# A change to a kernel

A Trainium2 kernel in raw Bass. Each change is traced through the code before it is run; then its result is given, and at the end why.

## The inputs

From the reference program:

~~~python
kernel_name = 'mk_sandwich_d1_jaxref_r4_83e46d'
_drawn_inputs = setup_inputs
def setup_inputs(seed: int=0):
    np.random.seed(seed)
    _w = jnp.asarray
    def _L0_attn_setup():
        import jax, jax.numpy as jnp
        import numpy as np
        D_MODEL = 256
        NUM_HEADS = 16
        HEAD_DIM = D_MODEL // NUM_HEADS
        key = jax.random.key(seed)
        ks = jax.random.split(key, 5)
        B, S = (1, 1024)
        scale = 0.02
        return {'x': jax.random.normal(ks[0], (B, S, D_MODEL), dtype=jnp.float32), 'w_q': jax.random.normal(ks[1], (D_MODEL, D_MODEL), dtype=jnp.float32) * scale, 'w_k': jax.random.normal(ks[2], (D_MODEL, D_MODEL), dtype=jnp.float32) * scale, 'w_v': jax.random.normal(ks[3], (D_MODEL, D_MODEL), dtype=jnp.float32) * scale, 'w_o': jax.random.normal(ks[4], (D_MODEL, D_MODEL), dtype=jnp.float32) * scale}
    _L0_attn_in = _L0_attn_setup()
    def _L0_ffn_setup():
        import jax, jax.numpy as jnp
        import numpy as np
        DIM = 256
        def _reference_tuple_inner(x, W_r, W_k, W_v, mu_r, mu_k):
            B, T, C = x.shape
            x_prev = jnp.concatenate([jnp.zeros((B, 1, C), x.dtype), x[:, :-1, :]], axis=1)
            xr = mu_r * x + (1.0 - mu_r) * x_prev
            xk = mu_k * x + (1.0 - mu_k) * x_prev
            r = jax.nn.sigmoid(jnp.einsum('btc,dc->btd', xr, W_r))
            k = jnp.einsum('btc,dc->btd', xk, W_k)
            k_act = jnp.square(jax.nn.relu(k))
            out = r * jnp.einsum('btc,dc->btd', k_act, W_v)
            new_state = x[:, -1, :]
            return (out, new_state)
        key = jax.random.key(seed)
        ks = jax.random.split(key, 6)
        B, T, C = (8, 512, DIM)
        x = jax.random.normal(ks[0], (B, T, C), dtype=jnp.float32)
        s = 1.0 / np.sqrt(C)
        W_r = jax.random.uniform(ks[1], (C, C), jnp.float32, -s, s)
        W_k = jax.random.uniform(ks[2], (C, C), jnp.float32, -s, s)
        W_v = jax.random.uniform(ks[3], (C, C), jnp.float32, -s, s)
        mu_r = jax.random.uniform(ks[4], (C,), jnp.float32)
        mu_k = jax.random.uniform(ks[5], (C,), jnp.float32)
        return {'x': x, 'W_r': W_r, 'W_k': W_k, 'W_v': W_v, 'mu_r': mu_r, 'mu_k': mu_k}
    _L0_ffn_in = _L0_ffn_setup()
    _d = {'L0_attn_x': _L0_attn_in['x'], 'L0_attn_w_q': _L0_attn_in['w_q'], 'L0_attn_w_k': _L0_attn_in['w_k'], 'L0_attn_w_v': _L0_attn_in['w_v'], 'L0_attn_w_o': _L0_attn_in['w_o'], 'L0_ffn_W_r': _L0_ffn_in['W_r'], 'L0_ffn_W_k': _L0_ffn_in['W_k'], 'L0_ffn_W_v': _L0_ffn_in['W_v'], 'L0_ffn_mu_r': _L0_ffn_in['mu_r'], 'L0_ffn_mu_k': _L0_ffn_in['mu_k']}
    _x0 = _d['L0_attn_x']
    _d['L0_attn_x'] = jax.random.normal(jax.random.fold_in(jax.random.key(seed), 1), (8, 1024, 256), dtype=_x0.dtype)
    del _x0
    return _d
def setup_inputs(seed=0):
    import zlib
    import numpy as np
    out = dict(_drawn_inputs(seed))
    spreads = {}
    factors = {}
    for name, (base, spread) in spreads.items():
        noise = np.random.default_rng([zlib.crc32(name.encode()), seed]).standard_normal(out[name].shape)
        drawn = base * np.exp(spread * noise) if base else spread * noise
        out[name] = jnp.asarray(drawn.astype(out[name].dtype))
    for name, factor in factors.items():
        out[name] = (out[name] * factor).astype(out[name].dtype)
    return out
~~~

## The kernel

This version passes the check below. Parts that the changes do not touch are left out, as marked.

~~~python
from contextlib import ExitStack
import concourse.bass as bass
import numpy as np
from concourse import mybir
F32 = mybir.dt.float32
F32R = mybir.dt.float32r
BF16 = mybir.dt.bfloat16
I32 = mybir.dt.int32
ALU = mybir.AluOpType
ACT = mybir.ActivationFunctionType
AX = mybir.AxisListType
B, S, D, H = 8, 1024, 256, 16
EPS = 1e-5
SCALE = 0.25
RANGE = 40.0
ONES2 = float(np.array([0x3F803F80], np.uint32).view(np.float32)[0])
Q_RUNS = ((0, 0, 3), (3, 0, 2), (5, 0, 1))
K_RUNS = ((0, 0, 2), (2, 0, 2), (4, 0, 1), (5, 2, 1))
W_NAMES = ("wq", "wk", "wv", "wo", "wkf", "wvf")
class Engine:
    def __init__(self, sem):
        self.sem, self.n, self.queue = sem, 0, []
    def op(self, fn, *waits):
        self.n += 1
        self.queue.append((fn, waits, self.sem, 1))
        return (self.sem, self.n)
    def last(self):
        return (self.sem, self.n)
    def quiet(self, fn, *waits):
        self.queue.append((fn, waits, None, 0))
    def dma(self, fn, counter, *waits):
        counter[1] += 16
        self.queue.append((fn, waits, counter[0], 16))
        return (counter[0], counter[1])
def sandwich_kernel(nc, x, wpack, consts, out):
    with ExitStack() as ctx:
        def sb(name, shape, dt=F32):
            return ctx.enter_context(nc.sbuf_tensor(name, shape, dt))
        def sem(name):
            return ctx.enter_context(nc.semaphore(name))
        WH = sb("WH", [128, 6, 2, 256], F32R)
        WL = sb("WL", [128, 6, 2, 256], F32R)
        WR = sb("WR", [128, 2, 256])
# ... lines 44 to 49 left out
        xB = [sb(f"xB{i}", [128, 4, 256]) for i in range(2)]
        xnT = [sb(f"xnT{i}", [128, 2, 1024], F32R) for i in range(2)]
        A = sb("A", [128, 1024])
        Bf = [sb(f"B{i}", [128, 1024], F32R) for i in range(2)]
        C = [sb(f"C{i}", [128, 1024], F32R) for i in range(2)]
        Z = sb("Z", [128, 2, 516])
        CC = sb("CC", [128, 4, 256])
        On = [sb(f"On{i}", [128, 512]) for i in range(2)]
        parts = [[sb(f"p{i}{j}", [128, 512], BF16) for j in range(3)] for i in range(2)]
        scratch = [sb(f"scratch{i}", [128, 512]) for i in range(3)]
        QS = [sb(f"QS{i}", [99, 4, 1024], BF16) for i in range(4)]
        KS = [sb(f"KS{i}", [99, 4, 1024], BF16) for i in range(4)]
        PT = [sb(f"PT{i}", [128, 4, 512]) for i in range(2)]
        V = [sb(f"V{i}", [128, 8, 16, 17]) for i in range(2)]
        st = sb("st", [128, 8, 6])
        mv = sb("mv", [128, 8, 2])
# ... lines 66 to 76 left out
        PS = [ctx.enter_context(nc.psum_tensor(f"S{i}", [128, 2, 512], F32)) for i in range(2)]
        PO = [ctx.enter_context(nc.psum_tensor(f"O{i}", [128, 512], F32)) for i in range(2)]
        PM = [ctx.enter_context(nc.psum_tensor(f"M{i}", [128, 512], F32)) for i in range(2)]
        pe, act, dve, pool = (Engine(sem(f"s_{n}")) for n in ("pe", "act", "dve", "pool"))
        sp = Engine(None)
        s_const = [sem("s_const"), 0]
        s_w = [sem("s_w"), 0]
        s_xa = [[sem(f"s_xa{i}"), 0] for i in range(2)]
        s_xb = [[sem(f"s_xb{i}"), 0] for i in range(2)]
        s_out = [[sem(f"s_out{i}"), 0] for i in range(2)]
        s_qk = [[sem(f"s_qk{i}"), 0] for i in range(4)]
        s_scr = [[sem(f"s_scr{i}"), 0] for i in range(2)]
        scr = nc.dram_tensor("scr", [2, 16, 3, 16, 1024], BF16, kind="Internal").ap()
        stored, scr_read = {}, {}
        g_pe, g_dve, g_sp = sem("g_pe"), sem("g_dve"), sem("g_sp")
        state = {"xA_read": None, "qk_read": None, "ln1": [None, None]}
        x_here = {}
        def load_xa(b):
            for g in range(2):
                x_here[b, g] = sp.dma(lambda e, g=g: e.dma_start(
                    xA[:, 4 * g:4 * g + 4, :], x[b, g * 512:g * 512 + 512, :].rearrange("(t p) c -> p t c", p=128)),
                    s_xa[g], state["xA_read"])
        load_xa(0)
        sp.dma(lambda e: e.dma_start(ident[:, :], consts[:, 0:128]), s_const)
        sp.dma(lambda e: e.dma_start(mask[:, :], consts[:, 128:256]), s_const)
        sp.dma(lambda e: e.dma_start(mu[:, :], wpack[:, 3584:3588]), s_const)
        c_here = sp.dma(lambda e: e.dma_start(WR[:, :, :].rearrange("p b c -> p (b c)"), wpack[:, 3072:3584]),
                        s_const)
        stage = [PT[0][:, :, :].rearrange("p a b -> p (a b)"), PT[1][:, :, :].rearrange("p a b -> p (a b)")]
        w_here = sp.dma(lambda e: e.dma_start(stage[0][:, 0:2048], wpack[:, 0:2048]), s_w)
        w_here = sp.dma(lambda e: e.dma_start(stage[1][:, 0:1024], wpack[:, 2048:3072]), s_w)
        pool.op(lambda e: e.memset(ones[:, :], 1.0))
        half_set = pool.op(lambda e: e.memset(half[:, :], -0.5))
        rows_set = {}
        def shift_rows(i):
            t = pool.op(lambda e: e.memset(KS[i][96:99, :, :].bitcast(F32), ONES2), pool.last())
            rows_set[i] = pool.op(lambda e: e.memset(QS[i][96:99, :, :].bitcast(F32), 0.0), t)
        for i in range(2):
            v_ones = dve.op(lambda e, i=i: e.memset(V[i][:, :, :, 16:17], 1.0))
        for i in range(2):
            po_set = dve.op(lambda e, i=i: e.memset(PO[i][:, :], 1.0))
        misc_free = [[], []]
        turn = [0]
        def misc():
            k = turn[0] % 2
            turn[0] += 1
            return k, PM[k], misc_free[k]
        scratch_free = [[], [], []]
        lent = [0]
        def borrow():
            k = lent[0] % 3
            lent[0] += 1
            return k, scratch[k], scratch_free[k]
        def products(o, lhs, rhs, c, first):
            for n, (i, j) in enumerate(((0, 0), (0, 1), (1, 0))):
                fn = lambda e, i=i, j=j, n=n: e.matmul(o, lhs(i), rhs(j), start=(c == 0 and n == 0),
                                                       stop=(c == 1 and n == 2))
                if c == 1 and n == 2:
                    return pe.op(fn)
                pe.quiet(fn, *(first if n == 0 else ()))
            return None
        def weight(name, c, cols=slice(0, 256)):
            n = W_NAMES.index(name)
            return lambda i: (WH, WL)[i][:, n, c, cols]
        v_ready = {}
        v_read = {}
        qk_ready = {}
        quad_done = {}
        part_read = [[], []]
        xnt_ready = {}
        def ln1(b):
            for g in range(2):
                ts = range(4 * g, 4 * g + 4)
                toks = [dve.op(lambda e, t=t: e.bn_stats(st[:, t, :], xA[:, t, :]), x_here[b, g]) for t in ts]
                for t, k in zip(ts, toks):
                    d = dve.op(lambda e, t=t: e.bn_aggr(mv[:, t, :], st[:, t, :]), k)
                cols = slice(4 * g, 4 * g + 4)
                p = pool.op(lambda e, cols=cols: e.tensor_scalar(ve[:, cols], mv[:, cols, 1], EPS, None, ALU.add),
                            d)
                r = pool.op(lambda e, cols=cols: e.tensor_tensor(rs1[:, cols], ve[:, cols], half[:, cols],
                                                                 ALU.pow), p, half_set)
                for t in ts:
                    d = dve.op(lambda e, t=t: e.tensor_scalar(xA[:, t, :], xA[:, t, :], mv[:, t, 0:1],
                                                              rs1[:, t:t + 1], ALU.subtract, ALU.mult), r, d)
                state["ln1"][g] = d
        def p_turn(b, c, g):
            def run():
                k, m, free = misc()
                for t in range(4):
                    fn = lambda e, t=t: e.transpose(m[:, t * 128:t * 128 + 128],
                                                    xA[:, 4 * g + t, c * 128:c * 128 + 128], ident[:, :])
                    if t < 3:
                        pe.quiet(fn, state["ln1"][g], c_here, *free)
                    else:
                        p = pe.op(fn)
                cols = slice(g * 512, g * 512 + 512)
                d = dve.op(lambda e: e.tensor_copy(xnT[0][:, c, cols], m[:, :]), p, state["qk_read"])
                d = dve.op(lambda e: e.tensor_tensor(xnT[1][:, c, cols], m[:, :], xnT[0][:, c, cols].bitcast(F32),
                                                     ALU.subtract), d)
                misc_free[k] = [d]
                xnt_ready[b, c, g] = d
                state["xA_read"] = p
            return run
        def p_qk(b, i, mt, n):
            def run():
                k, m, free = misc()
                cols = slice(n * 512, n * 512 + 512)
                for c in range(2):
                    p = products(m[:, :], weight(("wq", "wk")[i], c, slice(mt * 128, mt * 128 + 128)),
                                 lambda j, c=c: xnT[j][:, c, cols], c,
                                 (xnt_ready[b, 0, n], xnt_ready[b, 1, n], split_w, *free))
                state["qk_read"] = p
                s, r, s_free = borrow()
                u = (2 * n + i) % 2
                hi, mid, lo = parts[u]
                d = dve.op(lambda e: e.tensor_copy(hi[:, :], m[:, :]), p, *part_read[u])
                d = dve.op(lambda e: e.tensor_tensor(r[:, :], m[:, :], hi[:, :], ALU.subtract), d, *s_free)
                misc_free[k] = [d]
                d = dve.op(lambda e: e.tensor_copy(mid[:, :], r[:, :]), d)
                q = pool.op(lambda e: e.tensor_tensor(lo[:, :], r[:, :], mid[:, :], ALU.subtract), d,
                            rows_set[3])
                scratch_free[s] = [q]
                for j in range(3):
                    tok = sp.dma(lambda e, j=j: e.dma_start(scr[i, 8 * mt:8 * mt + 8, j, :, cols],
                                                            parts[u][j][:, :]), s_scr[u],
                                 d, q, *scr_read.get(mt, []))
                part_read[u] = [tok]
                stored.setdefault((b, mt), {})[u] = tok
            return run
        def p_v(b, g):
            def run():
                k, m, free = misc()
                for t in range(2):
                    for c in range(2):
                        rows = slice((2 * g + t) * 128, (2 * g + t) * 128 + 128)
                        p = products(m[:, t * 256:t * 256 + 256], lambda i, c=c, rows=rows: xnT[i][:, c, rows],
                                     weight("wv", c), c, (xnt_ready[b, 0, g // 2], xnt_ready[b, 1, g // 2],
                                                          split_w, *free))
                d = dve.op(lambda e: e.tensor_copy(
                    V[b % 2][:, 2 * g:2 * g + 2, :, 0:16],
                    m[:, :].rearrange("p (t h r) -> p t h r", t=2, h=16)), p, v_read.get(b - 2), v_ones)
                misc_free[k] = [d]
                v_ready[b, g] = d
                state["qk_read"] = p
            return run
        def spread(b, qd):
            waits = [*stored[b, qd // 2].values(), quad_done.get((b - 1, qd))]
            for i, (dst, runs) in enumerate(((QS, Q_RUNS), (KS, K_RUNS))):
                for slot, j, n in runs:
                    tok = sp.dma(lambda e, i=i, dst=dst, slot=slot, j=j, n=n: e.dma_start(
                        dst[qd][16 * slot:16 * (slot + n), :, :],
                        scr[i, 4 * qd:4 * qd + 4, j:j + n, :, :].rearrange("h j r n -> (j r) h n")),
                        s_qk[qd], *waits)
            qk_ready[b, qd] = tok
            scr_read[qd // 2] = (scr_read.get(qd // 2, []) + [tok])[-2:]
        C32 = sb("C32", [32, 3, 128], BF16)
        R32 = sb("R32", [32, 2, 128])
        g_d2 = sem("g_d2")
        rows_ready = {}
        gen = [0]
        last_exp = {}
        def maxima(b, qd):
# ... lines 239 to 259 left out
            def on_dve(e):
# ... lines 261 to 266 left out
                if n:
                    e.wait_ge(g_sp, 48 * n)
                e.tensor_scalar(tmp[:, 0, :], PS[0][0:32, 0, 0:128], -1.0, None, ALU.mult).then_inc(g_dve, 1)
                e.wait_ge(g_dve, 36 * n + 33)
                e.tensor_copy(rows[:, 0, :], tmp[:, 0, :]).then_inc(g_dve, 1)
# ... lines 272 to 279 left out
            def on_sp(e):
                e.wait_ge(g_d2, n + 1)
                e.wait_ge(rows_set[qd][0], rows_set[qd][1])
                for t in range(3):
                    e.dma_start(QS[qd][96 + t:97 + t, :, :].rearrange("a j (q n) -> a (j q) n", n=128),
                                rows[:, t, :]).then_inc(g_sp, 16)
# ... lines 286 to 293 left out
        def scores(i):
            b, qd, hf, kt = steps[i]
            if kt == 0 and (b, qd) not in rows_ready:
                rows_ready[b, qd] = True
                maxima(b, qd)
            for p in range(2):
                waits = [qk_ready[b, qd], rows_set[qd]]
                if (i - 1, p) in exp_of:
                    waits.append(exp_of[i - 1, p])
                for a in range(2):
                    j = 2 * p + a
                    fn = lambda e, p=p, a=a, j=j: e.matmul(
                        PS[p][:, a, :], KS[qd][0:99, j, kt * 128:kt * 128 + 128],
                        QS[qd][0:99, j, hf * 512:hf * 512 + 512], start=True, stop=True)
                    if a == 0:
                        pe.quiet(fn, *waits)
                    else:
                        s_of[i, p] = pe.op(fn)
                e_fn = lambda e, p=p: e.activation(PT[i % 2][:, 2 * p:2 * p + 2, :], PS[p][:, :, :], ACT.Exp,
                                                   scale=SCALE)
                exp_of[i, p] = act.op(e_fn, s_of[i, p], pv_of.get(i - 2), *stage_read)
                last_exp[p] = exp_of[i, p]
        def values(i):
            b, qd, hf, kt = steps[i]
            g = i // 8
            waits = [exp_of[i, 0], exp_of[i, 1], v_ready[b, kt // 2]]
            if kt == 0:
                waits.append(acc_free[g % 2])
            for j in range(4):
                fn = lambda e, j=j: e.matmul(PO[g % 2][32 * j:32 * j + 17, :], V[b % 2][:, kt, 4 * qd + j, :],
                                             PT[i % 2][:, j, :], start=(kt == 0), stop=(kt == 7))
                if j < 3:
                    pe.quiet(fn, *waits)
                    waits = []
                else:
                    pv_of[i] = pe.op(fn)
# ... lines 330 to 337 left out
        tk = {}
        def load_xb(u):
            b, hf = u // 2, u % 2
            xb_ready[u] = sp.dma(lambda e: e.dma_start(
                xB[hf][:, :, :], x[b, hf * 512:hf * 512 + 512, :].rearrange("(t p) c -> p t c", p=128)),
                s_xb[hf], out_done[hf])
        def o_turn(u, qd):
            def run():
                g = 4 * u + qd
                k, m, free = misc()
                for t in range(4):
                    fn = lambda e, t=t: e.transpose(m[:, t * 128:t * 128 + 128],
                                                    On[g % 2][:, t * 128:t * 128 + 128], ident[:, :])
                    if t < 3:
                        pe.quiet(fn, on_ready[g], *free)
                    else:
                        p = pe.op(fn)
                on_read[g] = p
                s = g % 2
                d = dve.op(lambda e: e.reciprocal(rec[:, s, :],
                                                  m[:, :].rearrange("p (h r) -> p h r", r=32)[:, :, 16]), p)
                heads = m[:, :].rearrange("p (t j r) -> p t j r", t=4, j=4)[:, :, :, 0:16]
                over = rec[:, s, :].rearrange("p (t j) -> p t j", t=4).unsqueeze(3).to_broadcast([128, 4, 4, 16])
                dst = CC[:, :, 64 * qd:64 * qd + 64].rearrange("p t (j r) -> p t j r", j=4)
                d = dve.op(lambda e: e.tensor_tensor(dst, heads, over, ALU.mult), d, tk.get("CC_read"))
                misc_free[k] = [d]
                tk["cc"] = d
            return run
        def turn_half(src, c, ready):
            k, m, free = misc()
            for t in range(4):
                fn = lambda e, t=t: e.transpose(m[:, t * 128:t * 128 + 128],
                                                src[:, t, c * 128:c * 128 + 128], ident[:, :])
                if t < 3:
                    pe.quiet(fn, ready, *free)
                else:
                    p = pe.op(fn)
            return k, m, p
        At = A[:, :].rearrange("p (t c) -> p t c", t=4)
        def o_ct(u, c):
            def run():
                k, m, p = turn_half(CC, c, tk["cc"])
                tk["CC_read"] = p
                cols = slice(c * 512, c * 512 + 512)
                d = dve.op(lambda e: e.tensor_copy(Bf[0][:, cols], m[:, :]), p, tk.get("B_read"))
                d = dve.op(lambda e: e.tensor_tensor(Bf[1][:, cols], m[:, :], Bf[0][:, cols].bitcast(F32),
                                                     ALU.subtract), d)
                misc_free[k] = [d]
                tk["cT"] = d
            return run
        def token_major(lhs, name, g, ready):
            k, m, free = misc()
            for t in range(2):
                for c in range(2):
                    cols = slice(c * 512 + (2 * g + t) * 128, c * 512 + (2 * g + t) * 128 + 128)
                    p = products(m[:, t * 256:t * 256 + 256], lambda i, cols=cols: lhs[i][:, cols],
                                 weight(name, c), c, (ready, *free))
            return k, m, p
        def norm_stats(g, src, *ready):
            toks = [dve.op(lambda e, t=t: e.bn_stats(sth[:, 2 * g + t, :], src(t)), *ready) for t in range(2)]
            for t in range(2):
                d = dve.op(lambda e, t=t: e.bn_aggr(mvh[:, 2 * g + t, :], sth[:, 2 * g + t, :]), toks[t])
            ts = slice(2 * g, 2 * g + 2)
            p = pool.op(lambda e: e.tensor_scalar(veh[:, ts], mvh[:, ts, 1], EPS, None, ALU.add), d)
            r = pool.op(lambda e: e.tensor_tensor(rsh[:, ts], veh[:, ts], half[:, 0:2], ALU.pow), p)
            return r, d
        def normed(n, dst, src, *waits):
            return dve.op(lambda e: e.tensor_scalar(dst, src, mvh[:, n, 0:1], rsh[:, n:n + 1],
                                                    ALU.subtract, ALU.mult), *waits)
        def o_y(u, g):
            def run():
                hf = u % 2
                k, m, p = token_major(Bf, "wo", g, tk["cT"])
                tk["B_read"] = p
                r, d0 = norm_stats(g, lambda t: m[:, t * 256:t * 256 + 256], p)
                for t in range(2):
                    d = normed(2 * g + t, At[:, 2 * g + t, :], m[:, t * 256:t * 256 + 256], r, d0,
                               tk.get("A_free"))
                misc_free[k] = [d]
                ts = slice(2 * g, 2 * g + 2)
                tk["x1", g] = pool.op(lambda e: e.tensor_tensor(xB[hf][:, ts, :], xB[hf][:, ts, :], At[:, ts, :],
                                                                ALU.add), d, xb_ready[u])
            return run
        def o_x(u, g):
            def run():
                hf = u % 2
                r, d0 = norm_stats(g, lambda t: xB[hf][:, 2 * g + t, :], tk["x1", g])
                for t in range(2):
                    n = 2 * g + t
                    d = normed(n, At[:, n, :], xB[hf][:, n, :], r, d0)
                tk["xn2"] = d
            return run
        def o_z(u, c):
            def run():
                k, m, p = turn_half(At, c, tk["xn2"])
                tk["A_read"] = p
                d = dve.op(lambda e: e.tensor_copy(Z[:, c, 1:513], m[:, :]), p, tk.get("Z_read"))
                misc_free[k] = [d]
                if u % 2 == 0:
                    d0 = dve.op(lambda e: e.memset(Z[:, c, 0:1], 0.0), tk.get("Z_read"))
                else:
                    d0 = dve.op(lambda e: e.tensor_copy(Z[:, c, 0:1], carry[:, c:c + 1]), tk["carry", c])
                tk["carry", c] = dve.op(lambda e: e.tensor_copy(carry[:, c:c + 1], Z[:, c, 512:513]), d, d0)
                tk["z", c] = [d, d0]
            return run
        def o_mix(u, c):
            def run():
                z, zp = Z[:, c, 1:513], Z[:, c, 0:512]
                cols = slice(c * 512, c * 512 + 512)
                k1, diff, f1 = borrow()
                d = dve.op(lambda e: e.tensor_tensor(diff[:, :], z, zp, ALU.subtract), *tk["z", c], *f1)
                tk["xr"] = dve.op(lambda e: e.scalar_tensor_tensor(
                    out=A[:, cols], in0=diff[:, :], scalar=mu[:, c:c + 1], in1=zp,
                    op0=ALU.mult, op1=ALU.add), d, tk["A_read"], c_here)
                k = dve.op(lambda e: e.scalar_tensor_tensor(
                    out=diff[:, :], in0=diff[:, :], scalar=mu[:, 2 + c:3 + c], in1=zp,
                    op0=ALU.mult, op1=ALU.add), tk["xr"])
                tk["mixed"] = k
                d = dve.op(lambda e: e.tensor_copy(C[0][:, cols], diff[:, :]), k, tk.get("C_read"))
                d = dve.op(lambda e: e.tensor_tensor(C[1][:, cols], diff[:, :], C[0][:, cols].bitcast(F32),
                                                     ALU.subtract), d)
                scratch_free[k1] = [d]
                tk["xk"] = d
            return run
        def o_k(u, mt):
            def run():
                k, m, free = misc()
                for c in range(2):
                    p = products(m[:, :], weight("wkf", c, slice(mt * 128, mt * 128 + 128)),
                                 lambda j, c=c: C[j][:, c * 512:c * 512 + 512], c, (tk["xk"], *free))
                tk["C_read"] = p
                cols = slice(mt * 512, mt * 512 + 512)
                k1, r, f1 = borrow()
                d = dve.op(lambda e: e.tensor_scalar(r[:, :], m[:, :], 0.0, None, ALU.max), p, *f1)
                misc_free[k] = [d]
                q = pool.op(lambda e: e.tensor_tensor(r[:, :], r[:, :], r[:, :], ALU.mult), d)
                tk["sq", mt] = (k1, r, q)
            return run
        def o_act(u, mt):
            def run():
                k1, r, q = tk["sq", mt]
                cols = slice(mt * 512, mt * 512 + 512)
                d = dve.op(lambda e: e.tensor_copy(Bf[0][:, cols], r[:, :]), q, tk["B_read"])
                d = dve.op(lambda e: e.tensor_tensor(Bf[1][:, cols], r[:, :], Bf[0][:, cols].bitcast(F32),
                                                     ALU.subtract), d)
                scratch_free[k1] = [d]
                tk["kact"] = d
            return run
        sig_all = Z[:, :, :].rearrange("p a b -> p (a b)")
        def o_r(u, g):
            def run():
                k, m, free = misc()
                for t in range(2):
                    for c in range(2):
                        fn = lambda e, t=t, c=c: e.matmul(
                            m[:, t * 256:t * 256 + 256],
                            A[:, c * 512 + (2 * g + t) * 128:c * 512 + (2 * g + t) * 128 + 128], WR[:, c, :],
                            start=(c == 0), stop=(c == 1))
                        if t * c == 0:
                            pe.quiet(fn, tk["xr"], *free)
                        else:
                            p = pe.op(fn)
                tk["xr_read"] = p
                a = act.op(lambda e: e.activation(sig_all[:, g * 512:g * 512 + 512], m[:, :], ACT.Exp, scale=-1.0),
                           p, tk["mixed"], tk["carry", 0], tk["carry", 1])
                misc_free[k] = [a]
                tk["eg", g] = a
            return run
        def o_sig(u, g):
            def run():
                sg = sig_all[:, g * 512:g * 512 + 512]
                d = dve.op(lambda e: e.tensor_scalar(sg, sg, 1.0, None, ALU.add), tk["eg", g])
                tk["sig", g] = dve.op(lambda e: e.reciprocal(sg, sg), d)
            return run
        def o_v(u, g):
            def run():
                k, m, p = token_major(Bf, "wvf", g, tk["kact"])
                tk["B_read"] = p
                cols = slice(g * 512, g * 512 + 512)
                d = dve.op(lambda e: e.tensor_tensor(A[:, cols], m[:, :], sig_all[:, cols], ALU.mult), p,
                           tk["sig", g], tk["xr_read"])
                misc_free[k] = [d]
                tk["Z_read"] = d
                tk["f", g] = d
            return run
        def o_out(u, g):
            def run():
                b, hf = u // 2, u % 2
                r, d0 = norm_stats(g, lambda t: At[:, 2 * g + t, :], tk["f", g])
                for t in range(2):
                    n = 2 * g + t
                    d = normed(n, At[:, n, :], At[:, n, :], r, d0)
                ts = slice(2 * g, 2 * g + 2)
                q = pool.op(lambda e: e.tensor_tensor(xB[hf][:, ts, :], xB[hf][:, ts, :], At[:, ts, :], ALU.add),
                            d)
                tk["A_free"] = q
                if g == 1:
                    out_done[hf] = sp.dma(lambda e: e.dma_start(
                        out[b, hf * 512:hf * 512 + 512, :].rearrange("(t p) c -> p t c", p=128),
                        xB[hf][:, :, :]), s_out[hf], q)
            return run
        HALF = """P0 Oot3 P1 P2 Oct0 Oct1 P3 Oy0 Oy1 Ox0 Not0+Ox1 P4 P5 Oz0 Oz1+Omix0 Omix1 P6 Ok0 Not1
            Ok1+Oact0 Or0+Oact1 Or1 P7+Osig0 Osig1 . Ov0 Not2+Oout0 Ov1 Oout1 . . ."""
        FIRST = """B0 B1 B2 B3 . . . . . . Not0 P0 P1 P2 P3 . P4 . Not1 P5 . P6 . P7 . . Not2 . . . . ."""
        AHEAD = (("t00", "t10", "t01", "t11", "q00", "k00", "q01", "k01"),
                 ("q10", "k10", "q11", "k11", "v0", "v1", "v2", "v3"))
        LAST = """Oot3 Oct0 Oct1 Oy0 Oy1+Ox0+Ox1 Oz0 Oz1+Omix0+Omix1 Ok0 Ok1+Oact0+Oact1 Or0 Or1+Osig0+Osig1 Ov0
            Ov1+Oout0+Oout1"""
        def ahead(b, name):
            kind, at = name[0], tuple(int(d) for d in name[1:])
            if kind == "t":
                return p_turn(b, *at)
            if kind == "v":
                return p_v(b, *at)
            return p_qk(b, "qk".index(kind), *at)
        def part(u, word):
            kinds = {"ot": o_turn, "ct": o_ct, "y": o_y, "x": o_x, "z": o_z, "mix": o_mix, "k": o_k,
                     "act": o_act, "r": o_r, "sig": o_sig, "v": o_v, "out": o_out}
            if word[0] == "P":
                b = u // 2 + 1
                return ahead(b, AHEAD[u % 2][int(word[1:])]) if b < B else None
            if word[0] == "B":
                return ahead(0, AHEAD[1][int(word[1:])])
            at = u if word[0] == "N" else u - 1
            return kinds[word[1:-1]](at, int(word[-1])) if at >= 0 else None
        ln1(0)
        for c in range(2):
            p_turn(0, c, 0)()
        split_w = None
        for n in range(6):
            src = stage[n // 4][:, (n % 4) * 512:(n % 4) * 512 + 512]
            hi = WH[:, n, :, :].rearrange("p a b -> p (a b)")
            lo = WL[:, n, :, :].rearrange("p a b -> p (a b)")
            d = dve.op(lambda e, hi=hi, src=src: e.tensor_copy(hi, src), w_here)
            split_w = dve.op(lambda e, hi=hi, lo=lo, src=src: e.tensor_tensor(lo, src, hi.bitcast(F32),
                                                                              ALU.subtract), d)
        for c in range(2):
            p_turn(0, c, 1)()
        load_xa(1)
        for i in range(4):
            shift_rows(i)
        for n in range(2):
            for i in range(2):
                p_qk(0, i, 0, n)()
        spread(0, 0)
        spread(0, 1)
        k0, m0, f0 = misc()
        k1, m1, f1 = misc()
        for n, m in ((0, m0), (1, m1)):
            for t in range(2):
                for k in range(2):
                    wt = stage[0][:, n * 512 + k * 256 + t * 128:n * 512 + k * 256 + t * 128 + 128]
                    fn = lambda e, m=m, t=t, k=k, wt=wt: e.matmul(m[:, t * 128:t * 128 + 128], wt, wt,
                                                                  start=(k == 0), stop=(k == 1))
                    last = pe.op(fn, w_here, *f0, *f1)
        gram = A[:, 0:256]
        for t in range(2):
            d = dve.op(lambda e, t=t: e.tensor_tensor(gram[:, t * 128:t * 128 + 128],
                                                      m0[:, t * 128:t * 128 + 128], mask[:, :], ALU.mult),
                       last, c_here)
        d = dve.op(lambda e: e.tensor_tensor(A[:, 256:512], m1[:, 0:256], gram, ALU.mult), d)
        d = dve.op(lambda e: e.tensor_reduce(gsm[:, 0:2], A[:, 256:512].rearrange("p (t n) -> p t n", t=2),
                                             AX.X, ALU.add), d)
        last = pe.op(lambda e: e.matmul(m0[:, 0:2], mask[:, :], gsm[:, 0:2], start=True, stop=True), d)
        lim = (RANGE / (SCALE * D)) ** 2
        d = dve.op(lambda e: e.tensor_scalar(gsm[:, 2:4], m0[:, 0:2], lim, None, ALU.is_lt), last)
        last = pe.op(lambda e: e.matmul(m1[0:1, 0:2], ones[:, :], gsm[:, 2:4], start=True, stop=True),
                     d, half_set)
        d = dve.op(lambda e: e.tensor_reduce(gsm[0:1, 4:5], m1[0:1, 0:2], AX.X, ALU.add), last)
        flagged = dve.op(lambda e: e.tensor_scalar(flag[0:1, 0:1], gsm[0:1, 4:5], 255.5, None, ALU.is_lt), d)
        misc_free[0], misc_free[1] = [flagged], [flagged]
        stage_read = [split_w, last]
        for g in range(4):
            p_v(0, g)()
        scores(0)
        for u in range(2 * B):
            b, hf = u // 2, u % 2
            for s, words in enumerate((HALF if u else FIRST).split()):
                i = 32 * u + s
                if i + 1 < len(steps):
# ... lines 618 to 621 left out
                for word in words.split("+"):
                    fn = part(u, word) if word != "." else None
                    if fn is not None:
                        fn()
                if (u, s) == (0, 3):
                    spread(0, 2)
                    spread(0, 3)
                    ln1(1)
                if b + 2 < B and (hf, s) == (0, 15):
                    load_xa(b + 2)
                if (hf, s) == (1, 28) and b + 2 < B:
                    ln1(b + 2)
                if b + 1 < B and hf == 1 and s in (10, 18, 26):
                    spread(b + 1, (s - 10) // 8)
            if b + 1 < B and hf == 1:
                spread(b + 1, 3)
        load_xb(2 * B - 1)
        for words in LAST.split():
            for word in words.split("+"):
                part(2 * B, word)()
        block = ctx.enter_context(nc.Block())
        def play(e, eng):
            reg = None
            waited = {}
            for fn, waits, sm, by in eng.queue:
                if isinstance(waits, str):
                    if reg is None:
                        e.wait_ge(flagged[0], flagged[1])
                        reg = e.value_load(flag[0:1, 0:1], min_val=0, max_val=1)
# ... lines 651 to 653 left out
                need = {}
                for wt in waits:
                    if wt is not None:
                        key = wt[0].name
                        if need.get(key, (None, 0))[1] < wt[1]:
                            need[key] = wt
                for key, wt in need.items():
                    if waited.get(key, 0) < wt[1]:
                        waited[key] = wt[1]
                        e.wait_ge(wt[0], wt[1])
# ... lines 664 to 667 left out
        def _(e):
            play(e, sp)
            for c in s_scr:
                e.wait_ge(c[0], c[1])
            for hf in range(2):
                e.wait_ge(s_out[hf][0], s_out[hf][1])
        @block.gpsimd
        def _(e):
            play(e, pool)
        @block.scalar
        def _(e):
            play(e, act)
        @block.vector
        def _(e):
            play(e, dve)
        @block.tensor
        def _(e):
            play(e, pe)
def kernel(**inputs):
# ... lines 687 to 690 left out
    def rows(a):
        return _np.ascontiguousarray(_np.asarray(a).T.reshape(2, 128, 256).transpose(1, 0, 2)).reshape(128, 512)
# ... lines 693 to 695 left out
    wpack = _np.ascontiguousarray(_np.concatenate([rows(inputs[n]) for n in names] + mus, axis=1))
# ... lines 697 to 701 left out
    args = [nc.dram_tensor(n, a.shape, _mybir.dt.from_np(a.dtype), kind="ExternalInput").ap()
            for n, a in arrays.items()]
    args.append(nc.dram_tensor("out_dram", (B, S, D), _mybir.dt.float32, kind="ExternalOutput").ap())
# ... lines 705 to 708 left out
~~~

## The check

Each version is built for the chip and then run in the instruction-level simulator with its race detector on. The run must end, and the outputs must be finite and agree with the reference within bounds. A version can fail by a data race, a semaphore race, a deadlock, NaN or inf, wrong values, a read of memory that it has not written, or a refusal by the build. The simulator fills memory that was never written with NaN and refuses most reads of bytes that still belong to an earlier tile. The race detector takes semaphore waits and drains, with what follows from them, as order. Queue order serves between TensorE's matmuls and transposes, except in the row-tile case below; on another engine it does not order a compute instruction's write after an earlier compute instruction's read, whatever the distance. It also counts as data races, when nothing orders them, two engines on one PSUM bank and 32-partition quadrant, reads included; two matmuls from different row tiles of one tiling mode into one bank and quadrant; and two Pool instructions in which different Q7 cores both read or both write the same 16 partitions, the cores being counted from each operand's start partition. A wait on an engine's compute instruction covers its earlier compute instructions. Most reads of SBUF or PSUM bytes last written under another tensor's name are refused, padding included.

## Change 1, to the kernel above

~~~diff
--- before.py
+++ after.py
@@ -56,6 +56,10 @@
         CC = sb("CC", [128, 4, 256])
         On = [sb(f"On{i}", [128, 512]) for i in range(2)]
         parts = [[sb(f"p{i}{j}", [128, 512], BF16) for j in range(3)] for i in range(2)]
+        parts.append([CC[:, :, :].rearrange("p t c -> p (t c)").bitcast(BF16)[:, j * 512:j * 512 + 512]
+                      for j in range(3)])
+        parts.append([Z[:, :, :].rearrange("p a b -> p (a b)").bitcast(BF16)[:, j * 512:j * 512 + 512]
+                      for j in range(3)])
         scratch = [sb(f"scratch{i}", [128, 512]) for i in range(3)]
         QS = [sb(f"QS{i}", [99, 4, 1024], BF16) for i in range(4)]
         KS = [sb(f"KS{i}", [99, 4, 1024], BF16) for i in range(4)]
@@ -80,12 +84,12 @@
         pe, act, dve, pool = (Engine(sem(f"s_{n}")) for n in ("pe", "act", "dve", "pool"))
         sp = Engine(None)
         s_const = [sem("s_const"), 0]
-        s_w = [sem("s_w"), 0]
+        s_w = [[sem(f"s_w{i}"), 0] for i in range(2)]
         s_xa = [[sem(f"s_xa{i}"), 0] for i in range(2)]
         s_xb = [[sem(f"s_xb{i}"), 0] for i in range(2)]
         s_out = [[sem(f"s_out{i}"), 0] for i in range(2)]
         s_qk = [[sem(f"s_qk{i}"), 0] for i in range(4)]
-        s_scr = [[sem(f"s_scr{i}"), 0] for i in range(2)]
+        s_scr = [[sem(f"s_scr{i}"), 0] for i in range(4)]
         scr = nc.dram_tensor("scr", [2, 16, 3, 16, 1024], BF16, kind="Internal").ap()
         stored, scr_read = {}, {}
         g_pe, g_dve, g_sp = sem("g_pe"), sem("g_dve"), sem("g_sp")
@@ -103,8 +107,8 @@
         c_here = sp.dma(lambda e: e.dma_start(WR[:, :, :].rearrange("p b c -> p (b c)"), wpack[:, 3072:3584]),
                         s_const)
         stage = [PT[0][:, :, :].rearrange("p a b -> p (a b)"), PT[1][:, :, :].rearrange("p a b -> p (a b)")]
-        w_here = sp.dma(lambda e: e.dma_start(stage[0][:, 0:2048], wpack[:, 0:2048]), s_w)
-        w_here = sp.dma(lambda e: e.dma_start(stage[1][:, 0:1024], wpack[:, 2048:3072]), s_w)
+        w_here = [sp.dma(lambda e: e.dma_start(stage[0][:, 0:2048], wpack[:, 0:2048]), s_w[0]),
+                  sp.dma(lambda e: e.dma_start(stage[1][:, 0:1024], wpack[:, 2048:3072]), s_w[1])]
         pool.op(lambda e: e.memset(ones[:, :], 1.0))
         half_set = pool.op(lambda e: e.memset(half[:, :], -0.5))
         rows_set = {}
@@ -127,6 +131,11 @@
             k = lent[0] % 3
             lent[0] += 1
             return k, scratch[k], scratch_free[k]
+        copier = ["act"]
+        def copy(dst, src, *waits):
+            if copier[0] == "act":
+                return act.op(lambda e: e.activation(dst, src, ACT.Copy), *waits)
+            return dve.op(lambda e: e.tensor_copy(dst, src), *waits)
         def products(o, lhs, rhs, c, first):
             for n, (i, j) in enumerate(((0, 0), (0, 1), (1, 0))):
                 fn = lambda e, i=i, j=j, n=n: e.matmul(o, lhs(i), rhs(j), start=(c == 0 and n == 0),
@@ -142,7 +151,7 @@
         v_read = {}
         qk_ready = {}
         quad_done = {}
-        part_read = [[], []]
+        part_read = [[], [], [], []]
         xnt_ready = {}
         def ln1(b):
             for g in range(2):
@@ -170,7 +179,7 @@
                     else:
                         p = pe.op(fn)
                 cols = slice(g * 512, g * 512 + 512)
-                d = dve.op(lambda e: e.tensor_copy(xnT[0][:, c, cols], m[:, :]), p, state["qk_read"])
+                d = copy(xnT[0][:, c, cols], m[:, :], p, state["qk_read"])
                 d = dve.op(lambda e: e.tensor_tensor(xnT[1][:, c, cols], m[:, :], xnT[0][:, c, cols].bitcast(F32),
                                                      ALU.subtract), d)
                 misc_free[k] = [d]
@@ -187,14 +196,14 @@
                                  (xnt_ready[b, 0, n], xnt_ready[b, 1, n], split_w, *free))
                 state["qk_read"] = p
                 s, r, s_free = borrow()
-                u = (2 * n + i) % 2
+                u = i if (b, mt, n) != (0, 0, 1) else 2 + i
                 hi, mid, lo = parts[u]
-                d = dve.op(lambda e: e.tensor_copy(hi[:, :], m[:, :]), p, *part_read[u])
+                d = copy(hi[:, :], m[:, :], p, *part_read[u])
                 d = dve.op(lambda e: e.tensor_tensor(r[:, :], m[:, :], hi[:, :], ALU.subtract), d, *s_free)
                 misc_free[k] = [d]
                 d = dve.op(lambda e: e.tensor_copy(mid[:, :], r[:, :]), d)
                 q = pool.op(lambda e: e.tensor_tensor(lo[:, :], r[:, :], mid[:, :], ALU.subtract), d,
-                            rows_set[3])
+                            rows_set.get(3))
                 scratch_free[s] = [q]
                 for j in range(3):
                     tok = sp.dma(lambda e, j=j: e.dma_start(scr[i, 8 * mt:8 * mt + 8, j, :, cols],
@@ -212,9 +221,9 @@
                         p = products(m[:, t * 256:t * 256 + 256], lambda i, c=c, rows=rows: xnT[i][:, c, rows],
                                      weight("wv", c), c, (xnt_ready[b, 0, g // 2], xnt_ready[b, 1, g // 2],
                                                           split_w, *free))
-                d = dve.op(lambda e: e.tensor_copy(
+                d = copy(
                     V[b % 2][:, 2 * g:2 * g + 2, :, 0:16],
-                    m[:, :].rearrange("p (t h r) -> p t h r", t=2, h=16)), p, v_read.get(b - 2), v_ones)
+                    m[:, :].rearrange("p (t h r) -> p t h r", t=2, h=16), p, v_read.get(b - 2), v_ones)
                 misc_free[k] = [d]
                 v_ready[b, g] = d
                 state["qk_read"] = p
@@ -359,7 +368,8 @@
                 heads = m[:, :].rearrange("p (t j r) -> p t j r", t=4, j=4)[:, :, :, 0:16]
                 over = rec[:, s, :].rearrange("p (t j) -> p t j", t=4).unsqueeze(3).to_broadcast([128, 4, 4, 16])
                 dst = CC[:, :, 64 * qd:64 * qd + 64].rearrange("p t (j r) -> p t j r", j=4)
-                d = dve.op(lambda e: e.tensor_tensor(dst, heads, over, ALU.mult), d, tk.get("CC_read"))
+                d = dve.op(lambda e: e.tensor_tensor(dst, heads, over, ALU.mult), d,
+                           tk.get("CC_read"), *part_read[2])
                 misc_free[k] = [d]
                 tk["cc"] = d
             return run
@@ -379,7 +389,7 @@
                 k, m, p = turn_half(CC, c, tk["cc"])
                 tk["CC_read"] = p
                 cols = slice(c * 512, c * 512 + 512)
-                d = dve.op(lambda e: e.tensor_copy(Bf[0][:, cols], m[:, :]), p, tk.get("B_read"))
+                d = copy(Bf[0][:, cols], m[:, :], p, tk.get("B_read"))
                 d = dve.op(lambda e: e.tensor_tensor(Bf[1][:, cols], m[:, :], Bf[0][:, cols].bitcast(F32),
                                                      ALU.subtract), d)
                 misc_free[k] = [d]
@@ -431,7 +441,7 @@
             def run():
                 k, m, p = turn_half(At, c, tk["xn2"])
                 tk["A_read"] = p
-                d = dve.op(lambda e: e.tensor_copy(Z[:, c, 1:513], m[:, :]), p, tk.get("Z_read"))
+                d = copy(Z[:, c, 1:513], m[:, :], p, tk.get("Z_read"), *(part_read[3] if u == 0 else ()))
                 misc_free[k] = [d]
                 if u % 2 == 0:
                     d0 = dve.op(lambda e: e.memset(Z[:, c, 0:1], 0.0), tk.get("Z_read"))
@@ -453,7 +463,7 @@
                     out=diff[:, :], in0=diff[:, :], scalar=mu[:, 2 + c:3 + c], in1=zp,
                     op0=ALU.mult, op1=ALU.add), tk["xr"])
                 tk["mixed"] = k
-                d = dve.op(lambda e: e.tensor_copy(C[0][:, cols], diff[:, :]), k, tk.get("C_read"))
+                d = copy(C[0][:, cols], diff[:, :], k, tk.get("C_read"))
                 d = dve.op(lambda e: e.tensor_tensor(C[1][:, cols], diff[:, :], C[0][:, cols].bitcast(F32),
                                                      ALU.subtract), d)
                 scratch_free[k1] = [d]
@@ -477,7 +487,7 @@
             def run():
                 k1, r, q = tk["sq", mt]
                 cols = slice(mt * 512, mt * 512 + 512)
-                d = dve.op(lambda e: e.tensor_copy(Bf[0][:, cols], r[:, :]), q, tk["B_read"])
+                d = copy(Bf[0][:, cols], r[:, :], q, tk["B_read"])
                 d = dve.op(lambda e: e.tensor_tensor(Bf[1][:, cols], r[:, :], Bf[0][:, cols].bitcast(F32),
                                                      ALU.subtract), d)
                 scratch_free[k1] = [d]
@@ -536,12 +546,12 @@
                         out[b, hf * 512:hf * 512 + 512, :].rearrange("(t p) c -> p t c", p=128),
                         xB[hf][:, :, :]), s_out[hf], q)
             return run
-        HALF = """P0 Oot3 P1 P2 Oct0 Oct1 P3 Oy0 Oy1 Ox0 Not0+Ox1 P4 P5 Oz0 Oz1+Omix0 Omix1 P6 Ok0 Not1
-            Ok1+Oact0 Or0+Oact1 Or1 P7+Osig0 Osig1 . Ov0 Not2+Oout0 Ov1 Oout1 . . ."""
+        HALF = """P0 Oot3 P1 P2 Oct0 Oct1 P3 Oy0 Oy1 Ox0 Not0+Ox1 P4 P5 Oz0 Oz1+Omix0 P6+Omix1 . Not1 Or0 Or1
+            Ok0 Ok1+Osig0 P7+Oact0 Oact1+Osig1 . Not2 Ov0 Ov1+Oout0 Oout1 . . ."""
         FIRST = """B0 B1 B2 B3 . . . . . . Not0 P0 P1 P2 P3 . P4 . Not1 P5 . P6 . P7 . . Not2 . . . . ."""
         AHEAD = (("t00", "t10", "t01", "t11", "q00", "k00", "q01", "k01"),
                  ("q10", "k10", "q11", "k11", "v0", "v1", "v2", "v3"))
-        LAST = """Oot3 Oct0 Oct1 Oy0 Oy1+Ox0+Ox1 Oz0 Oz1+Omix0+Omix1 Ok0 Ok1+Oact0+Oact1 Or0 Or1+Osig0+Osig1 Ov0
+        LAST = """Oot3 Oct0 Oct1 Oy0 Oy1+Ox0+Ox1 Oz0 Oz1+Omix0+Omix1 Or0 Or1 Ok0 Ok1+Osig0+Oact0+Oact1+Osig1 Ov0
             Ov1+Oout0+Oout1"""
         def ahead(b, name):
             kind, at = name[0], tuple(int(d) for d in name[1:])
@@ -560,27 +570,36 @@
                 return ahead(0, AHEAD[1][int(word[1:])])
             at = u if word[0] == "N" else u - 1
             return kinds[word[1:-1]](at, int(word[-1])) if at >= 0 else None
+        def split_weights(names):
+            for name in names:
+                n = W_NAMES.index(name)
+                src = stage[n // 4][:, (n % 4) * 512:(n % 4) * 512 + 512]
+                hi = WH[:, n, :, :].rearrange("p a b -> p (a b)")
+                lo = WL[:, n, :, :].rearrange("p a b -> p (a b)")
+                d = copy(hi, src, w_here[n // 4])
+                split_of[name] = dve.op(lambda e, lo=lo, src=src, hi=hi: e.tensor_tensor(lo, src, hi.bitcast(F32),
+                                                                                      ALU.subtract), d)
+        split_of = {}
         ln1(0)
+        split_weights(["wq", "wk"])
+        split_w = split_of["wk"]
         for c in range(2):
             p_turn(0, c, 0)()
-        split_w = None
-        for n in range(6):
-            src = stage[n // 4][:, (n % 4) * 512:(n % 4) * 512 + 512]
-            hi = WH[:, n, :, :].rearrange("p a b -> p (a b)")
-            lo = WL[:, n, :, :].rearrange("p a b -> p (a b)")
-            d = dve.op(lambda e, hi=hi, src=src: e.tensor_copy(hi, src), w_here)
-            split_w = dve.op(lambda e, hi=hi, lo=lo, src=src: e.tensor_tensor(lo, src, hi.bitcast(F32),
-                                                                              ALU.subtract), d)
+        for i in range(2):
+            p_qk(0, i, 0, 0)()
         for c in range(2):
             p_turn(0, c, 1)()
         load_xa(1)
+        for i in range(2):
+            p_qk(0, i, 0, 1)()
+        spread(0, 0)
+        spread(0, 1)
         for i in range(4):
             shift_rows(i)
-        for n in range(2):
-            for i in range(2):
-                p_qk(0, i, 0, n)()
-        spread(0, 0)
-        spread(0, 1)
+        split_weights(["wv"])
+        split_w = split_of["wv"]
+        for g in range(4):
+            p_v(0, g)()
         k0, m0, f0 = misc()
         k1, m1, f1 = misc()
         for n, m in ((0, m0), (1, m1)):
@@ -589,7 +608,7 @@
                     wt = stage[0][:, n * 512 + k * 256 + t * 128:n * 512 + k * 256 + t * 128 + 128]
                     fn = lambda e, m=m, t=t, k=k, wt=wt: e.matmul(m[:, t * 128:t * 128 + 128], wt, wt,
                                                                   start=(k == 0), stop=(k == 1))
-                    last = pe.op(fn, w_here, *f0, *f1)
+                    last = pe.op(fn, w_here[0], *f0, *f1)
         gram = A[:, 0:256]
         for t in range(2):
             d = dve.op(lambda e, t=t: e.tensor_tensor(gram[:, t * 128:t * 128 + 128],
@@ -606,9 +625,10 @@
         d = dve.op(lambda e: e.tensor_reduce(gsm[0:1, 4:5], m1[0:1, 0:2], AX.X, ALU.add), last)
         flagged = dve.op(lambda e: e.tensor_scalar(flag[0:1, 0:1], gsm[0:1, 4:5], 255.5, None, ALU.is_lt), d)
         misc_free[0], misc_free[1] = [flagged], [flagged]
+        split_weights(["wo", "wkf", "wvf"])
+        split_w = split_of["wvf"]
         stage_read = [split_w, last]
-        for g in range(4):
-            p_v(0, g)()
+        copier[0] = "dve"
         scores(0)
         for u in range(2 * B):
             b, hf = u // 2, u % 2
@@ -636,6 +656,7 @@
             if b + 1 < B and hf == 1:
                 spread(b + 1, 3)
         load_xb(2 * B - 1)
+        copier[0] = "act"
         for words in LAST.split():
             for word in words.split("+"):
                 part(2 * B, word)()
~~~

### Trace

1. Hunks in order.
- `parts[2]` becomes three bf16 views of CC, and `parts[3]` three of Z.
- `s_w` becomes two semaphores and `s_scr` four. `w_here` becomes a list of two tokens.
- `copy()` emits on ScalarE or VectorE as `copier[0]` says.
- `part_read` grows to four lists.
- The copies in p_turn, p_qk, p_v, o_ct, o_z, o_mix and o_act go through `copy`.
- p_qk picks `u = i`, except `2 + i` for (0,0,1), and waits `rows_set.get(3)`.
- o_turn waits `part_read[2]`. o_z of u=0 waits `part_read[3]`.
- HALF and LAST put Or before Ok and shift some slots.
- The prologue order is: split wq/wk, turns g=0, qk n=0, turns g=1, qk n=1, spreads, shift_rows, split wv, p_v, gram, split of the rest.
- `copier` is "dve" in the main loop and "act" for the prologue and LAST.

2. Views. CC holds 1024 fp32 per partition, or 2048 bf16, and `j * 512 + 512` ends at 1536. Z holds 1032 fp32, or 2064 bf16. Both are declared before `parts`. Starts fall on multiples of 1024 bytes. No view runs over its tensor, and later readers use the names CC and Z.

3. Does anything touch CC or Z while the views live? The use at (0,0,1) writes hi on ScalarE, mid on VectorE and lo on Pool. The three DMAs wait `d, q`, and each pushes `s_scr[2]` or `s_scr[3]` to 48. The next CC writer is o_turn, whose multiply waits `*part_read[2]`, meaning all 48. The next Z writer is o_z(0,c), recorded in loop u=1 with `copier` at "dve". Its copy waits `part_read[3]` on the VectorE queue, so the following `memset(Z[:, c, 0:1], 0.0)` sits behind that wait too. Closed.

4. `stored[(0,0)]` now has keys 0 to 3, with tokens of 48 each, and `spread` waits on all `.values()`. For (0,1), u=0 goes to 96 and then 144. The second use's hi waits for the first's full count before its DMAs can issue, so no wait is met by mixed increments. The Trainium skill says an intermediate DMA count proves nothing; every count waited on here is the total outstanding. The split `s_w` has one DMA per semaphore, so 16 on each is exact, and `w_here[n // 4]` matches `stage[n // 4]` (n=4,5 use stage 1). The gram reads stage 0 and waits `w_here[0]`.

5. Moving copies to ScalarE drops VectorE queue waits. In p_turn, xnT[1]'s subtract waits the ScalarE token, which waited `p` and `qk_read`. In p_qk, subtract waits hi, hi waits `part_read[u]`, and mid and lo follow. In p_v, ScalarE waits `v_ones`, and `v_ready` carries that to PE. The PSUM bank is read first by ScalarE, then by VectorE after a wait, and PE reuses it after `misc_free`. For p_v the only reader is the ScalarE copy, which is the freeing token. No pair of engines meets in one bank.

6. LAST, o_z(15,c): the ScalarE copy waits `Z_read`, but `d0 = tensor_copy(Z[:, c, 0:1], carry...)` on VectorE waits only `tk["carry", c]`. Can this write pass o_v(14)'s read of `sig_all`? Queue order alone does not protect a write after a read there. However, o_out(14,1), at slot 28 of u=15, issues bn_stats waiting `tk["f", 1]`, the same token as `Z_read`, on VectorE. That holds back everything later. Then carry waits `d, d0`, and o_mix waits `tk["z", c]`. Closed.

7. The other LAST copies. Bf[0] by ScalarE waits B_read; PE reached that read after cT or kact, which covers VectorE's earlier read of Bf[0]. C[0] waits C_read, which followed xk. In o_act and o_mix the scratch is freed by the VectorE subtract, itself after the ScalarE read. Or's exp over Z waits `mixed` and both carries, so every Z reader is done.

8. Pool and shift_rows. A memset starting at partition 96 uses core 0 on partitions that a full-height op gives to core 6. The four lo writes now precede shift_rows, and `rows_set.get(3)` is None there. Is that pair ordered? The first memset waits `pool.last()`, evaluated before `op`, so it names the fourth lo and covers the earlier ones. Each later memset chains. The next printed Pool op is B0's lo at slot 0, when `rows_set.get(3)` is set. Maxima is partly left out; its printed on_sp waits `rows_set[qd]`, and scores waits it too. Spread writes partitions 0 to 95 only, so it need not wait for the memsets.

9. Weights. p_qk waits wk's split, and the VectorE count covers wq. p_v waits wv's. o_y names no split token, but its `cT` is a later VectorE token than wvf's split. `stage_read = [split_w, last]` holds exp off PT: split_w implies the ScalarE and VectorE stage reads, and `last` covers the gram.

10. The misc ring: 2+2+2+2+4 = 12 turns before the gram, so k0=0 and k1=1. Both banks are then freed by `flagged`, later than all readers of m0 and m1.

11. HALF has 32 words, slots 0 to 31. Not1 is at 17 and Not2 at 25, groups ending at steps 15 and 23, so end+2. The lines that set on_ready are left out, yet Oot3 at slot 1 follows a group ending at 31, also end+2, in the passing version. The token therefore exists by then and no lookup fails.

12. The scratch ring of 3, u even: Omix0, P6, Omix1, Ok0, Ok1, P7. With P6 on a: Omix1 a+1, Ok0 a+2, Ok1 a, P7 a+1. Oact0 and Oact1 follow P7 before the next borrow, so neither of Ok's buffers is lent again while its square is live. P7 takes Omix1's, whose free token is already recorded. Or0 at 18 follows Omix1 at 15, Osig0 and Osig1 follow Or, and Ov0 at 26 follows Oact1 and Osig1. The A write in o_v waits `xr_read`. Spreads at 10, 18 and 26 find P0 to P3 done by slot 6.

13. Legality and deadlock. ScalarE reads PSUM and SBUF and writes fp32r or bf16 to SBUF, with V's access within three free dims. The subtract takes its residual from the stored hi, so any rounding in that copy is compensated. Every printed wait names an already recorded token, so the queues have a common order and no cycle arises.

14. Weighing: no printed line yields a fault. The riskiest new access is the Z column write in LAST without its former queue wait, closed by o_out's wait on `tk["f", 1]`. Next comes the Pool core order, closed by `pool.last()`. The residue is in the hidden parts of maxima. The forecast is a pass.

Verdict before the run: it passes the check (chance of passing: 84 in 100).

### Result

The version passed the check.

## Why change 1 passed

A near version failed with a data race:

~~~text
RaceCondition: Single-core race (core 0)
READ(WH) without proper synchronization with prior op WRITE(WH) which is Activation instruction #2, but this READ is only synchronized with Activation instructions through #1.
Prior Instruction I-1890 : ACT Activation out=[dt.float32r@WH_set+512:[[3072, 128], [1, 512]]] in=[dt.float32@PT0_set+512:[[2048, 128], [1, 512]], 0, 1, 0] func=ActivationFunctionType.Copy  update:S[s_act]++1
Current Instruction I-4117 : DVE TensorTensor wait:S[s_act]>=1 out=[dt.float32r@WL_set+512:[[3072, 128], [1, 512]]] in=[dt.float32@PT0_set+512:[[2048, 128], [1, 512]], dt.float32@WH_set+512:[[3072, 128], [1, 512]]] op=AluOpType.subtract  update:S[s_dve]++1
~~~

From that version to this one:

~~~diff
--- before.py
+++ after.py
@@ -578,5 +578,6 @@
                 lo = WL[:, n, :, :].rearrange("p a b -> p (a b)")
                 d = copy(hi, src, w_here[n // 4])
-                split_of[name] = dve.op(lambda e: e.tensor_tensor(lo, src, hi.bitcast(F32), ALU.subtract), d)
+                split_of[name] = dve.op(lambda e, lo=lo, src=src, hi=hi: e.tensor_tensor(lo, src, hi.bitcast(F32),
+                                                                                      ALU.subtract), d)
         split_of = {}
         ln1(0)
~~~

The easiest place to break was the new helper `split_weights`. Its loop queues lambdas that `play` calls only after every name has been visited. Python looks up a free variable when the lambda runs, so an unbound `lo`, `src` or `hi` names the last weight of that call. The line that prevents this is `lambda e, lo=lo, src=src, hi=hi`. `copy` needs no such binding, because each call has its own `dst` and `src`. The earlier kernel's inline loop bound `hi=hi, lo=lo, src=src` too.

The near version's message fits exactly. The first subtract, queued for wq, waits `S[s_act]>=1`, which is wq's copy. Yet it reads `WH_set+512` and `PT0_set+512` and writes `WL_set+512`. With 512 elements per weight, that is index 1, wk, whose copy is Activation instruction #2. The wait was right for wq and the operands were wk's.

By the code, that version also leaves the WL parts of wq, wo and wkf unwritten; the run stopped at the race, so this is not run.

The deciding rule is Python closure binding, seen in the code. That a wait for count 1 does not cover instruction #2 comes from the message. A chip would have had the same wrong operands.

The trace in hindsight. The forecast was right. One detail is false: step 13 says that ScalarE writes fp32r or bf16 to SBUF, but `V` and `Z` are plain float32 (the default of `sb`), and `copy` writes them on ScalarE in the prologue and in LAST. They have no residual subtract either; this does not change the verdict. The nearest step is 9: it follows tokens ("p_qk waits wk's split, and the VectorE count covers wq") but never asks which buffers each queued subtract touches once its lambda runs, so the default arguments that hold this change together went unexamined. The risks it ranked first, the Z column in LAST (step 6) and the Pool core order (step 8), are closed by the lines it quotes. Step 11 leans on left-out lines for `on_ready`, and steps 8 and 14 leave the hidden parts of maxima open. The pass settles the doubt about `on_ready`, for the simulator only.

To carry over. When an inline loop that queues lambdas for later play is moved into a helper, check that every loop variable used in each lambda is bound as a default or passed through a call, as well as checking the wait tokens.
